# A change to a kernel

A Trainium2 kernel in raw Bass. Each change is traced through the code before it is run; then its result is given, and at the end why.

## The inputs

From the reference program:

~~~python
kernel_name = 'mk_gnn_resnorm_d4_gnn_r64_90af4f'
~~~

The reference program's inputs, by name, type and shape:

~~~text
x: float32 [50000, 128]
src: int32 [25000]
dst: int32 [25000]
edge_attr_128: float32 [25000, 128]
edge_weight: float32 [25000]
L0_gnn_weight: float32 [128, 128]
L0_gnn_bias: float32 [128]
L1_gnn_W: float32 [5, 128, 128]
L1_gnn_b: float32 [5, 128]
L1_gnn_gamma: float32 [5, 128]
L1_gnn_beta: float32 [5, 128]
L2_gnn_W: float32 [128, 128]
L2_gnn_b: float32 [128]
L2_gnn_We: float32 [128, 128]
L2_gnn_be: float32 [128]
L3_gnn_coeffs_t: float32 [3]
L3_gnn_lin_weight: float32 [3, 128, 128]
L3_gnn_lin_bias: float32 [3, 128]
L3_gnn_att_src: float32 [3, 1, 4, 32]
L3_gnn_att_dst: float32 [3, 1, 4, 32]
~~~

## The kernel

This version passes the check below. Parts that the changes do not touch are left out, as marked.

~~~python
import concourse.bass as bass
from concourse import mybir
from contextlib import ExitStack
F32, BF16, I32, U8 = mybir.dt.float32, mybir.dt.bfloat16, mybir.dt.int32, mybir.dt.uint8
ALU, ACT, AX = mybir.AluOpType, mybir.ActivationFunctionType, mybir.AxisListType
P, D = 128, 128
N, E = 50000, 25000
TE = 125
T = E // TE
GR = 4
U = 2 * GR
IT = T // U
TG = T // 2
RG = 16
NG = RG // GR
LI = T // RG
LREM = (T - LI * RG) // GR
TP = T + U
POS = T * P
NL = 5
HEADS, CH = 4, D // 4
NC_ = N // P
TAIL0 = NC_ * P
TAIL = N - TAIL0
NJ = 13
CHUNKS = NC_ // NJ
SLOTS = 3
# ... lines 28 to 31 left out
def build(nc, x0, src, dst, ea, ew, w0, b0, w1, b1, gamma, beta, w2, b2, we, be, coef, linw, linb, asrc, adst, out):
# ... lines 33 to 37 left out
    def sem(name):
        phase.append(nc.alloc_semaphore(name=name))
        return phase[-1]
# ... lines 41 to 46 left out
    def sems(name, n):
        return [sem(f"{name}{i}") for i in range(n)]
    def pool_sems(name, n):
        return [ctx.enter_context(nc.semaphore(f"{name}{i}")) for i in range(n)]
    def dram(name, shape, dt=F32):
        return nc.dram_tensor(name, shape, dt).ap()
    with ctx:
        keys_d = dram("keys_d", (T, P), U8)
        coef_d = dram("coef_d", (4, T * P))
        agg = dram("agg", (N, D))
        x1 = dram("x1", (N, D))
        x2n = dram("x2n", (N, D + 1))
        x3 = dram("x3", (N, D))
# ... lines 60 to 65 stand in the diff
        ident = sb("ident", [P, P])
        iota_i = sb("iota_i", [P, NC_ + 1], I32)
        iota_f = sb("iota_f", [P, NC_ + 1])
        iota_h = sb("iota_h", [P, NC_ + 2], mybir.dt.float16)
        part_i = sb("part_i", [P, 1], I32)
        part_f = sb("part_f", [P, 1])
        ones = sb("ones", [P, P])
        minus_half = sb("minus_half", [P, NC_ + 1])
        zcol = sb("zcol", [P, P])
        keycol = sb("keycol", [P, TP])
        wcol = sb("wcol", [P, TP])
        wccol = sb("wccol", [P, TP])
# ... lines 78 to 80 left out
        gidx = sb("gidx", [P, TP], I32)
        ends = sb("ends", [P, GR + T, 2])
        isnode0 = sb("isnode0", [P, TP])
        newseg = sb("newseg", [TG, 2, P])
# ... lines 85 to 88 left out
        G = sb("G", [P, RG, D + HEADS])
        Y = sb("Y", [P, RG, D])
        M = sb("M", [P, U, P])
        HT = sb("HT", [P, GR, P])
        OT = sb("OT", [P, GR, P])
        UT = sb("UT", [P, GR, P])
        UO = sb("UO", [P, GR, P])
# ... lines 96 to 102 left out
        wplus = sb("wplus", [P, D])
        bias = sb("bias", [P, D])
# ... lines 105 to 107 left out
        col = sb("col", [P, 8])
# ... lines 109 to 119 left out
        tt = sb("tt", [P, NJ])
        cf = sb("cf", [4, 2, GR * P])
        rows4 = sb("rows4", [4, 2 * D])
        PS = ctx.enter_context(nc.psum_tensor("PS", [P, 8, 4, P], F32))
        CAR, SUM, PA, PB, PC, ACC1, ACC2 = 0, 1, 3, 5, 7, 6, 7
        def bank(b, n=512):
            return PS[:, b, :, :].rearrange("p a b -> p (a b)")[:, 0:n]
        def steady(eng, *values):
            for v in values:
                if not isinstance(v, int):
                    eng.lower_val(v)
            eng.wait_ge(s_go, 1)
        credits = []
        def credit(s, n):
            credits.append(s)
            nc.vector.memset(note[:, len(credits) - 1:len(credits)], 0.0).then_inc(s, n)
        chain = {}
        def link(eng, name, ins):
            s, v = chain[name]
            ins.then_inc(s, 1)
            chain[name] = (s, v + 1)
            eng.wait_ge(s, v + 1)
# ... lines 142 to 155 left out
        s_ms, s_ld, s_id, s_tr, s_ky, s_tp, s_zf = (sem(n) for n in ("s_ms", "s_ld", "s_id", "s_tr", "s_ky", "s_tp", "s_zf"))
        s_tl, s_cr, s_cf, s_cs = (sem(n) for n in ("s_tl", "s_cr", "s_cf", "s_cs"))
        with nc.Block() as block:
            @block.sync
            def _(sp):
                sp.wait_ge(s_ms, 3)
                n = 0
                for g in range(2):
                    lo = g * TG * TE
                    for t_, v in ((DI, dst), (SI, src), (WF, ew)):
                        sp.dma_start(t_[:, g, 1:TE + 1],
                                     v[lo:lo + TG * TE].rearrange("(t e) -> t e", e=TE)).then_inc(s_ld, 16)
                        n += 1
                prev = dst[0:E].rearrange("(t e) -> t e", e=TE)
                with nc.allow_non_contiguous_dma(reason="one edge of each tile"):
                    sp.dma_start(DI[1:TG, 0, 0:1], prev[0:TG - 1, TE - 1:TE]).then_inc(s_ld, 16)
                    sp.dma_start(DI[:, 1, 0:1], prev[TG - 1:T - 1, TE - 1:TE]).then_inc(s_ld, 16)
                    sp.dma_start(DI[:, 0, TE + 1:TE + 2], prev[1:TG + 1, 0:1]).then_inc(s_ld, 16)
                    sp.dma_start(DI[0:TG - 1, 1, TE + 1:TE + 2], prev[TG + 1:T, 0:1]).then_inc(s_ld, 16)
# ... lines 175 to 309 left out
        hi, lo = hip[:, :, 0:T], lop[:, :, 0:T]
# ... lines 311 to 517 left out
        before = big[:, 2400:2400 + P]
# ... lines 519 to 594 left out
        def areas(widths, at=0, slots=2):
            got = []
# ... lines 597 to 614 left out
        def ln_stats(dve, V, c, s, n, st, per=2):
# ... lines 616 to 662 left out
        def norm_pass(tag, loads, V, X, xw, into, make_v, extra_x=None, pe_part=None, prelude=None,
                      pool_part=None):
            ld, vr, rdy, done, stored, st, xtra, used, ps, rooted, fix = (sems(tag + n, SLOTS) for n in (
                "_ld", "_v", "_rdy", "_x", "_st", "_s", "_xt", "_us", "_ps", "_rt", "_fx"))
            pre = sem(tag + "_pre")
            with nc.Block() as block:
                @block.sync
                def _(sp):
                    if prelude:
                        prelude[0](sp, pre)
                    for c, s, n in chunks(sp, SLOTS):
                        np_, nj = size(c)
                        sp.wait_ge(vr[s], n)
                        for buf, t, w in loads:
                            sp.dma_start(buf[s][0:np_, 0:nj, :], chunk(t, c, w)).then_inc(ld[s], 16)
                @block.vector
                def _(dve):
                    if prelude:
                        dve.wait_ge(pre, prelude[1])
                    def to_stats(c, s, n):
                        steady(dve, 16 * len(loads) * (n + 1), n)
                        dve.wait_ge(ld[s], 16 * len(loads) * (n + 1))
# ... lines 685 to 688 left out
                    if pool_part:
                        def with_variance(c, s, n):
                            to_stats(c, s, n)
                            np_, nj = size(c)
                            dve.wait_ge(st[s], 3 * n + 2)
                            nc.vector.tensor_scalar(vv[0:np_, s, 0:nj], mv[0:np_, s, 0:nj, 1], EPS, None,
                                                    ALU.add).then_inc(st[s], 1)
# ... lines 696 to 700 left out
                def _(act):
                    def root(c, s, n):
                        np_, nj = size(c)
                        steady(act, 3 * n + 3, n)
                        act.wait_ge(st[s], 3 * n + 3)
                        act.wait_ge(rdy[s], n)
                        nc.scalar.sqrt(sd[0:np_, s, 0:nj], vv[0:np_, s, 0:nj]).then_inc(rooted[s], 1)
                    def finish(c, s, n):
# ... lines 709 to 716 left out
                        act.dma_start(chunk(into, c, xw), X[s][0:np_, 0:nj, 0:xw]).then_inc(stored[s], 16)
# ... lines 718 to 738 left out
        m_sum = sem("m_sum")
        a_rel = sems("a_rel", SLOTS)
        def load_bias0(sp, pre):
            sp.dma_start(bias[:], b0.partition_broadcast(P)).then_inc(pre, 16)
        def make_x1(dve, c, s, n, used, vr):
            np_, nj = size(c)
            y, x = YA[s][0:np_, 0:nj, :], XA[s][0:np_, 0:nj, :]
            nc.vector.tensor_tensor(y, y, wide(bias, np_, nj), ALU.add).then_inc(a_rel[s], 1)
# ... lines 747 to 760 left out
        g_got, g_cp = ctx.enter_context(nc.semaphore("g_got")), sem("g_cp")
        def positions(pool):
            for t in range(T):
                pool.indirect_dma_start(gidx[:, t:t + 1], None, lastpos, bass.IndirectOffsetOnAxis(
                    ap=src_i[:, t:t + 1], axis=0)).then_inc(g_got, 16)
            pool.wait_ge(g_got, 16 * T)
            nc.gpsimd.tensor_copy(gidx[:, T:TP], gidx[:, 0:U]).then_inc(g_cp, 1)
# ... lines 768 to 772 left out
        ZB_, HZB = (PA, PA + 1), (PB, PC)
        l_w, l_wr, l_col, l_base, l_mask, l_lr, l_ch, l_row, l_sum, l_ev, l_xt, l_xc, l_yl, l_sq = (
            sem("l_" + n) for n in "w wr col base mask lr ch row sum ev xt xc yl sq".split())
        l_got = pool_sems("l_got", RG)
        l_u, l_h, l_hc, l_z, l_za, l_hz = (sems("l_" + n, 2) for n in "u h hc z za hz".split())
        l_tab = sems("l_tab", NG)
        def tab_in(k):
            return tabs[2] if k == 0 else tabs[(k + 1) % 2]
# ... lines 781 to 787 stand in the diff
            with eng.Fori(0, LI) as i:
                for q in range(NG):
                    yield i, q
# ... lines 791 to 797 stand in the diff
            return zt[:, bass.ds((U * i + GR * h) * D, GR * D)].rearrange("p (s f) -> p s f", f=D)
        def rows_of(tab, tile):
            return tab.rearrange("(p t) f -> p t f", t=T)[:, bass.ds(tile, GR), :]
# ... lines 801 to 807 stand in the diff
            stored = [16 * slot_uses(q) * round_no(l, k + 1) for q in range(NG)]
            steady(pool, *stored)
            for q in range(NG):
                pool.wait_ge(l_tab[q], stored[q])
            for t in range(T):
                if t >= RG and t % U == 0:
                    free = g0 + (t - RG) // GR + 2
                    steady(pool, free, OPS * free + 1)
                    pool.wait_ge(l_sum, free)
# ... lines 817 to 824 stand in the diff
            return zt[:, bass.ds((RG * i + GR * q) * D, GR * D)].rearrange("p (s f) -> p s f", f=D)
        def two_ahead(eng, one, two):
            for q in range(2):
                one(0, q)
            for i, q in group_loop(eng):
# ... lines 830 to 866 stand in the diff
            def scaled(i, q):
                h, f = q % 2, IT * (l - 1) + half(i, q)
                steady(act, f)
                act.wait_ge(l_h[h], f)
                nc.scalar.activation(UR[h][:], zt_of(i, q), ACT.Identity, scale=scol[:, 0:1],
                                     bias=tcol[:, 0:1]).then_inc(l_u[h], 1)
            def kept(i, q):
                h, f = q % 2, IT * (l - 1) + half(i, q)
# ... lines 875 to 878 left out
                nc.scalar.copy(HTR[h][:], zt_of(i, q)).then_inc(l_hc[h], 1)
            two_ahead(act, scaled, kept)
        def turn_dve(dve, l):
            def leaky(i, q):
                h = q % 2
                dve.wait_ge(l_u[h], IT * (l - 1) + half(i, q) + 1)
                nc.vector.scalar_tensor_tensor(zt_of(i, q), UR[h][:], 0.01, UR[h][:], ALU.mult,
                                               ALU.max).then_inc(l_h[h], 1)
            def first_state(i, q):
                h = q % 2
                dve.wait_ge(l_hz[h], IT * (l - 1) + half(i, q) + 1)
                dve.wait_ge(l_tab[q], 16 * (slot_uses(q) * round_no(l, 0) + i))
                nc.vector.tensor_tensor(group_of(Y, q), PS[:, HZB[h], :, :], wide(bias, P, GR),
                                        ALU.add).then_inc(l_ev, 1)
            two_ahead(dve, leaky, first_state)
        def turn_pe(pe, l):
# ... lines 895 to 901 stand in the diff
        def inner_act(act, l):
            for i, q in group_loop(act):
                h, n = q % 2, IT * (l - 1) + NG // 2 * i + q // 2
                steady(act, IT * l, n)
                act.wait_ge(l_hz[h], IT * l)
                act.wait_ge(l_z[h], n)
# ... lines 908 to 916 stand in the diff
            for i, q in group_loop(dve):
                h, g, tile = q % 2, g0 + NG * i + q, RG * i + GR * q
                dve.wait_ge(l_sum, g)
                for j in range(GR):
                    ins = edge_mask(tile + GR + j, GR * (1 - h) + j, wccol)
                ins.then_inc(l_mask, 1)
                if inner(l, k):
                    n = IT * (l - 1) + NG // 2 * i + q // 2
                    dve.wait_ge(l_z[h], n + 1)
                    nc.vector.tensor_tensor(zt[:, bass.ds(tile * D, GR * D)].rearrange("p (s f) -> p s f", f=D),
                                            PS[:, ZB_[h], :, :], wide(bias, P, GR), ALU.add).then_inc(l_za[h], 1)
                running_sums(dve, g, tile, 0, lambda j, q=q: G[0:1, GR * q + j, 0:D],
                             lambda jj: PS[0:1, CAR, jj, :], carry[:, 0:D], l_row, l_ch)
                nc.vector.tensor_copy(lring[:, GR * h:GR * h + GR],
                                      lastc[:, bass.ds(tile + U, GR)]).then_inc(l_lr, 1)
# ... lines 932 to 938 stand in the diff
                        dve.wait_ge(l_za[h], n + 1)
                    dve.wait_ge(l_tab[q], 16 * (slot_uses(q) * round_no(l, k + 1) + i))
                    nc.vector.tensor_tensor(group_of(Y, q), PS[:, SUM + h, :, :],
                                            zt[:, bass.ds(tile * D, GR * D)].rearrange("p (s f) -> p s f", f=D),
                                            ALU.add).then_inc(l_ev, 1)
# ... lines 944 to 951 stand in the diff
                here = ends[:, bass.ds(GR + tile + j, 1), :].rearrange("p a b -> p (a b)")
                nc.tensor.matmul(PS[:, ACC1, 0, 0:2], Y[:, GR * h + j, :], here, start=False, stop=False,
                                 skip_group_check=True)
                nc.tensor.matmul(PS[:, ACC2, 0, 0:2], SQ[h][:, j, :], here, start=False, stop=False,
                                 skip_group_check=True)
        def l1_pe(pe, l, k):
            g0 = 2 * rounds(l, k)
            last = k == NL - 1
            for i, q in group_loop(pe):
                h, g, tile = q % 2, g0 + NG * i + q, RG * i + GR * q
                gl = 2 * IT * l + NG * i + q
# ... lines 963 to 977 left out
                for j in range(GR):
                    s = GR * q + j
                    if j == 0:
                        pe.wait_ge(l_mask, g + 1)
                        if last and h == 0:
                            pe.wait_ge(l_xc, gl)
                    pe.wait_ge(l_ch, OPS * g + j + 2)
                    if last:
                        ins = nc.tensor.matmul(PS[:, PA + h, j, :], G[:, s, 0:D], M[:, GR * h + j, :],
                                               start=True, stop=True)
                        if j == GR - 1:
                            ins.then_inc(l_xt, 1)
                    ins = nc.tensor.matmul(PS[:, SUM + h, j, :], M[:, GR * h + j, :], G[:, s, 0:D],
# ... lines 991 to 1000 stand in the diff
        l_pw = sem("l_pw")
        def inverse_deviation(pool, l):
            steady(pool, NCOEF * (l - 1) + 4)
            pool.wait_ge(l_col, NCOEF * (l - 1) + 4)
            nc.gpsimd.tensor_tensor(col[:, 3:4], col[:, 1:2], minus_half[:, 0:1], ALU.pow).then_inc(l_pw, 1)
        def coefficients(dve, l):
            v = NCOEF * (l - 1)
            dve.wait_ge(l_acc, 4 * (l - 1) + 4)
            nc.vector.tensor_scalar(col[:, 0:1], PS[:, ACC1, 0, 0:1], 1.0 / N, None, ALU.mult)
            nc.vector.tensor_copy(rcol[:], PS[:, ACC1, 0, 1:2])
            nc.vector.tensor_scalar(col[:, 1:2], PS[:, ACC2, 0, 0:1], 1.0 / N, None, ALU.mult).then_inc(l_col, 1)
            dve.wait_ge(l_col, v + 1)
            nc.vector.tensor_tensor(col[:, 2:3], col[:, 0:1], col[:, 0:1], ALU.mult).then_inc(l_col, 1)
            dve.wait_ge(l_col, v + 2)
            nc.vector.tensor_tensor(col[:, 1:2], col[:, 1:2], col[:, 2:3], ALU.subtract).then_inc(l_col, 1)
            dve.wait_ge(l_col, v + 3)
            nc.vector.tensor_scalar(col[:, 1:2], col[:, 1:2], EPS, None, ALU.add).then_inc(l_col, 1)
            dve.wait_ge(l_pw, l)
            nc.vector.tensor_tensor(scol[:], col[:, 3:4], gb[:, 0, bass.ds(l - 1, 1)], ALU.mult).then_inc(l_col, 1)
            dve.wait_ge(l_col, v + 5)
            nc.vector.tensor_tensor(col[:, 2:3], col[:, 0:1], scol[:], ALU.mult).then_inc(l_col, 1)
            dve.wait_ge(l_col, v + 6)
            nc.vector.tensor_tensor(tcol[:], gb[:, 1, bass.ds(l - 1, 1)], col[:, 2:3], ALU.subtract).then_inc(l_col, 1)
# ... lines 1024 to 1028 left out
        s_gb, l_rb, l_fin = sem("s_gb"), sem("l_rb"), sem("l_fin")
        with nc.Block() as block:
            @block.sync
            def _(sp):
                with nc.allow_non_contiguous_dma(reason="ten short columns"):
                    sp.dma_start(gb[:, 0, :], gamma.rearrange("l f -> f l")).then_inc(s_gb, 16)
                    sp.dma_start(gb[:, 1, :], beta.rearrange("l f -> f l")).then_inc(s_gb, 16)
                def layer(l):
                    if isinstance(l, int):
                        wl, bl = w1[l], b1[l]
                    else:
# ... lines 1040 to 1061 stand in the diff
            @block.vector
            def _(dve):
                last_segments(dve, wccol)
                nc.vector.memset(carry[:], 0.0).then_inc(l_ch, 1)
                nc.vector.tensor_copy(lring[:], lastc[:, 0:U]).then_inc(l_lr, 2)
                for j in range(GR):
                    ins = edge_mask(j, j, wccol)
                ins.then_inc(l_mask, 1)
                dve.wait_ge(s_gb, 32)
                def layer(l):
                    if isinstance(l, int):
                        link(dve, "dve", nc.vector.tensor_scalar(mcol[:], PS[:, ACC1, 0, 0:1], 1.0 / N, None, ALU.mult))
                        nc.vector.tensor_scalar(HT[:, 0, :], ones[:], mcol[:, 0:1], None, ALU.mult).then_inc(l_base, 1)
                        dve.wait_ge(l_w, 32)
                        nc.vector.tensor_tensor(wplus[:], wmat[:], ident[:], ALU.add).then_inc(l_wr, 1)
# ... lines 1077 to 1101 stand in the diff
                link(dve, "dve", nc.vector.tensor_tensor(col[:, 4:5], col[:, 4:5], tcol[:], ALU.add))
                link(dve, "dve", nc.vector.tensor_scalar(col[:, 5:6], col[:, 4:5], 0.01, None, ALU.mult))
                link(dve, "dve", nc.vector.tensor_tensor(col[:, 4:5], col[:, 4:5], col[:, 5:6], ALU.max))
                nc.vector.tensor_scalar(HT[:, 0, :], ones[:], col[:, 4:5], None, ALU.mult).then_inc(l_rb, 1)
                dve.wait_ge(l_fin, 1)
                nc.vector.tensor_copy(row_a[:], PS[:, PB, 0, :])
            @block.scalar
# ... lines 1109 to 1116 stand in the diff
                        inner_act(act, l)
                    last_act(act, l)
                over_layers(act, layer)
            @block.tensor
            def _(pe):
                def layer(l):
                    if isinstance(l, int):
# ... lines 1124 to 1137 stand in the diff
                                                 skip_group_check=True).then_inc(l_acc, 1)
                        l1_pe(pe, l, k)
                    for a in (ACC1, ACC2):
                        nc.tensor.matmul(PS[:, a, 0, 0:2], zcol[:], ones[:, 0:2], start=False, stop=True,
                                         skip_group_check=True).then_inc(l_acc, 1)
                over_layers(pe, layer)
                pe.wait_ge(l_rb, 1)
                nc.tensor.matmul(PS[:, PB, 0, :], HT[:, 0, :], ident[:], start=True, stop=True).then_inc(l_fin, 1)
# ... lines 1146 to 1151 left out
        def norm_column(act, c, s, n, xtra):
            np_, nj = size(c)
            steady(act)
            nc.scalar.copy(X2[s][0:np_, 0:nj, D], columns(nsrc, c)).then_inc(xtra[s], 1)
        norm_pass("B", [(XB, x1, D)], VB, X2, D + 1, x2n, make_x2, extra_x=norm_column)
        end_phase()
        CW = 2 * D
        CMB = big[:, 0:U * CW].rearrange("p (s f) -> p s f", f=CW)
        at = U * CW
# ... lines 1161 to 1169 left out
        c_w, c_one, c_lc, c_idx, c_lr, c_mask, c_ch, c_row, c_sum, c_evac, c_cnt, c_root, c_inv, c_wm, c_t, c_y = (
            sem("c_" + n) for n in "w one lc idx lr mask ch row sum evac cnt root inv wm t y".split())
        c_got, c_put, c_ea = pool_sems("c_got", U), pool_sems("c_put", U), sems("c_ea", 2)
# ... lines 1173 to 1175 left out
        with nc.Block() as block:
            @block.sync
            def _(sp):
                sp.dma_start(W2, w2).then_inc(c_w, 16)
                sp.dma_start(WE, we).then_inc(c_w, 16)
                sp.dma_start(BE, be.partition_broadcast(P)).then_inc(c_w, 16)
                sp.wait_ge(c_one, 1)
                with sp.Fori(0, IT) as i:
                    for h in range(2):
                        sp.wait_ge(c_ch, OPS * (2 * i + h))
                        sp.dma_start(CMB[1:TE + 1, GR * h:GR * h + GR, D:2 * D],
                                     ea[bass.ds((U * i + GR * h) * TE, GR * TE), :]
                                     .rearrange("(j p) f -> p j f", p=TE)).then_inc(c_ea[h], 16)
            @block.gpsimd
            def _(pool):
                last_node = pool.to_reg(N - 1)
                def gather(i, h):
                    g = 2 * i + h
                    for j in range(GR * h, GR * h + GR):
# ... lines 1195 to 1197 left out
                        pool.indirect_dma_start(G[:, j, 0:D + 1], None, x2n, bass.IndirectOffsetOnAxis(
                            ap=ridx[:, j:j + 1], axis=0)).then_inc(c_got[j], 16)
# ... lines 1200 to 1218 left out
            def _(dve):
# ... lines 1220 to 1236 left out
                def normed(i, h):
# ... lines 1238 to 1244 left out
                    nc.vector.tensor_copy(ridx[:, js], src_i[:, bass.ds(U * i + U + GR * h, GR)]).then_inc(c_idx, 1)
# ... lines 1246 to 1336 left out
        DX = D + 2 * HEADS
        X2L, YL, VC, X3, O3 = areas([D + 1, D, D, D, DX])
        at = 2 * NJ * (4 * D + 1 + DX)
# ... lines 1340 to 1797 left out
~~~

## The check

Each version is built for the chip and then run in the instruction-level simulator with its race detector on. The run must end, and the outputs must be finite and agree with the reference within bounds. A version can fail by a data race, a semaphore race, a deadlock, NaN or inf, wrong values, a read of memory that it has not written, or a refusal by the build. The simulator fills memory that was never written with NaN and refuses most reads of bytes that still belong to an earlier tile. The race detector takes semaphore waits and drains, with what follows from them, as order. Queue order serves between TensorE's matmuls and transposes, except in the row-tile case below; on another engine it does not order a compute instruction's write after an earlier compute instruction's read, whatever the distance. It also counts as data races, when nothing orders them, two engines on one PSUM bank and 32-partition quadrant, reads included; two matmuls from different row tiles of one tiling mode into one bank and quadrant; and two Pool instructions in which different Q7 cores both read or both write the same 16 partitions, the cores being counted from each operand's start partition. A wait on an engine's compute instruction covers its earlier compute instructions. Most reads of SBUF or PSUM bytes last written under another tensor's name are refused, padding included.

## Change 1, to the kernel above

~~~diff
--- before.py
+++ after.py
@@ -60,6 +60,8 @@
         xt_d = dram("xt_d", (N, D + HEADS))
         ad_d = dram("ad_d", (N, HEADS))
         lastpos = dram("lastpos", (N, 1), I32)
+        pair_d = dram("pair_d", (T * P, 2))
+        hi_d = dram("hi_d", (TG, P), U8)
         tabs = [dram(f"tab{i}", (POS, D)) for i in range(3)]
         big = sb("big", [P, T * (D + HEADS)])
         keyrow = sb("keyrow", [P, TP * P], U8)
@@ -781,7 +783,7 @@
         def tab_out(k):
             return tabs[2] if k < 0 else tabs[k % 2]
         def round_no(l, k):
-            return l * NL + k - 1
+            return (l - 1) * NL + k
         def slot_uses(q):
             return LI + (1 if q < LREM else 0)
         def group_loop(eng):
@@ -791,7 +793,7 @@
             for q in range(LREM):
                 yield LI, q
         def rounds(l, k):
-            return (l * NL + k - 1) * IT
+            return ((l - 1) * NL + k) * IT
         def group_of(ring, h):
             return ring[:, GR * h:GR * h + GR, :]
         def zt_group(i, h):
@@ -801,7 +803,7 @@
         def l1_store(sp, l, k):
             n0 = rounds(l, k + 1)
             for i, q in group_loop(sp):
-                sp.wait_ge(l_ev, 2 * n0 + NG * i + q + 1)
+                sp.wait_ge(l_ev, 2 * n0 + NG * i + q + 2)
                 sp.dma_start(rows_of(tab_out(k), RG * i + GR * q), group_of(Y, q)).then_inc(l_tab[q], 16)
         def l1_gather(pool, l, k):
             g0 = 2 * rounds(l, k)
@@ -817,8 +819,7 @@
                     pool.wait_ge(l_ch, OPS * free + 1)
                 pool.indirect_dma_start(G[:, t % RG, 0:D], None, tab_in(k), bass.IndirectOffsetOnAxis(
                     ap=gidx[:, t:t + 1], axis=0)).then_inc(l_got[t % RG], 16)
-        l_rows, l_cfz = sem("l_rows"), sem("l_cfz")
-        l_cf, l_ou = sems("l_cf", 2), sems("l_ou", 2)
+        l_rows = sem("l_rows")
         def half(i, q):
             return NG // 2 * i + q // 2
         def zt_of(i, q):
@@ -830,37 +831,262 @@
                 if not (isinstance(i, int) and i == LI):
                     one(i + (q + 2) // NG, (q + 2) % NG)
                 two(i, q)
-        def start_sp(sp):
-            def load(i, q):
-                sp.wait_ge(l_ou[q % 2], half(i, q))
-                sp.dma_start(cf[:, q % 2, :], coef_d[:, bass.ds((RG * i + GR * q) * P, GR * P)]).then_inc(l_cf[q % 2], 16)
-            def store(i, q):
-                sp.wait_ge(l_ev, NG * i + q + 1)
-                sp.dma_start(rows_of(tab_out(0), RG * i + GR * q), group_of(Y, q)).then_inc(l_tab[q], 16)
-            two_ahead(sp, load, store)
-        def start_pe(pe):
+        flatY, flatG = Y[:].rearrange("p s f -> p (s f)"), G[:].rearrange("p s f -> p (s f)")
+        HALF = TG // 2
+        OHQ = 4
+        def bank2(b):
+            return PS[:, 2 * b:2 * b + 2, :, :].rearrange("p b s c -> p b (s c)")[:, :, 0:2 * T]
+        EC = ends[:, GR:GR + T, 0].rearrange("p (g t) -> p g t", g=2)
+        OH = big[:, 0:TG * P].rearrange("p (t e) -> p t e", e=P)
+        LOH = big[:, TG * P:TG * P + TG * T // 2].bitcast(BF16).rearrange("p (t n) -> p t n", n=T)
+        at = TG * P + TG * T // 2
+        HIR = big[:, at:at + TG * P // 4].bitcast(U8)
+        at += TG * P // 4
+        CT = big[:, at:at + 2 * T]
+        QF, QI, REST, HAS, GF = (flatG[:, T * k:T * k + T] for k in range(5))
+        QI = QI.bitcast(I32)
+        LOF = flatG[:, 5 * T:6 * T]
+        G2 = flatG[:, 8 * T:9 * T].bitcast(I32)
+        SELP = [v.rearrange("p (j k n) -> p j k n", j=2, k=2) for v in (
+            flatG[:, 0:4 * T], flatG[:, 4 * T:8 * T], flatY[:, 4 * T:8 * T])]
+        GS = flatY[:, 0:2 * T].rearrange("p (t k) -> p t k", k=2)
+        WV = flatY[:, 2 * T:4 * T].rearrange("p (k t) -> p k t", k=2)
+        rowbuf = cf[0:1].rearrange("p h f -> p (h f)")
+        tile_keep = rowbuf[:, 0:T]
+        run = rowbuf[:, T:3 * T + 2].rearrange("p (k t) -> p k t", k=2)
+        AB = UT[0:TG].rearrange("p s f -> p (s f)").rearrange("p (g i k) -> p g i k", g=2, k=2)
+        SAD = UO[0:TG].rearrange("p s f -> p (s f)").rearrange("p (k g i) -> p k g i", k=2, g=2)
+        KPS, KP = (OT[0:TG].rearrange("p s f -> p (s f)")[:, 2 * P * b:2 * P * b + 2 * P]
+                   .rearrange("p (g i) -> p g i", g=2) for b in range(2))
+        A5 = KPS
+        HI8 = HT[0:TG, 1, 0:P // 4].bitcast(U8)
+        tail = HT[0:TG, 2, 0:6].rearrange("p (k g) -> p k g", g=2)
+        cin1 = HT[0:TG, 2, 8:12].rearrange("p (k g) -> p k g", g=2)
+        C3 = big[:, T * P:T * P + 3 * T].rearrange("p (k t) -> p k t", k=3)
+        GP = flatG[:, 0:9 * T].rearrange("p (m k t) -> p m k t", m=3, k=3)
+        part12 = HT[:, 3, 0:12]
+        all12 = HT[:, 3, 16:28]
+        rcols = HT[:, 3, 32:36]
+        rr = HT[:, 3, 40:49].rearrange("p (m k) -> p m k", m=3)
+        r1s = HT[:, 3, 52:55]
+        s12 = HT[:, 3, 56:60]
+        (o_ld, o_ab, o_st, o_idx, o_got, o_hi, o_h8, o_hr, o_oh, o_ct, o_tb, o_pg, o_tt, o_v, o_vt, o_tl, o_cr,
+         o_co, o_cs, o_c3, o_sm, o_ex, o_rt, o_rd) = (
+            sem("o_" + n) for n in ("ld ab st idx got hi h8 hr oh ct tb pg tt v vt tl cr co cs c3 sm ex rt rd").split())
+        o_cf = sems("o_cf", NG)
+        SR = NL - 1
+        def scalars_sp(sp):
+            for k, row in enumerate((0, 2)):
+                sp.dma_start(SAD[:, k, :, :], coef_d[row, :].rearrange("(g t i) -> t g i", g=2, i=P)).then_inc(o_ld, 16)
+            sp.wait_ge(o_ab, 1)
+            table = pair_d.rearrange("(g t i) k -> t g (i k)", g=2, i=P)
+            rows_ab = AB.rearrange("p g i k -> p g (i k)")
+            sp.dma_start(table, rows_ab).then_inc(o_st, 16)
+            sp.wait_ge(o_h8, 1)
+            sp.dma_start(hi_d, HI8).then_inc(o_hr, 16)
+            sp.wait_ge(o_hr, 16)
+            sp.dma_start(HIR, hi_d.rearrange("t i -> (t i)").partition_broadcast(P)).then_inc(o_hr, 16)
+            for r in range(1, SR):
+                sp.wait_ge(o_ab, r + 1)
+                sp.dma_start(table, rows_ab).then_inc(o_st, 16)
+            sp.wait_ge(o_co, 1)
+            for k, v in enumerate((A5, SAD[:, 0, :, :], SAD[:, 1, :, :])):
+                sp.dma_start(coef_d[k, :].rearrange("(g t i) -> t g i", g=2, i=P), v).then_inc(o_cs, 16)
+            sp.wait_ge(o_cs, 48)
+            for g in range(T // GR):
+                q = g % NG
+                if g >= NG:
+                    sp.wait_ge(o_ex, g - NG + 1)
+                sp.dma_start(Y[0:3, GR * q:GR * q + GR, :], coef_d[0:3, GR * g * P:GR * (g + 1) * P]
+                             .rearrange("k (s f) -> k s f", f=P)).then_inc(o_cf[q], 16)
+        def scalars_pool(pool):
+            pool.wait_ge(o_idx, 1)
+            for r in range(SR):
+                pool.wait_ge(o_st, 16 * (r + 1))
+                for t in range(TG, T):
+                    pool.indirect_dma_start(GS[:, t, :], None, pair_d, bass.IndirectOffsetOnAxis(
+                        ap=G2[:, t:t + 1], axis=0)).then_inc(o_got, 16)
+        def scalars_dve(dve):
+            e = slice(1, TE + 1)
+            dve.wait_ge(o_ld, 32)
+            for k in range(2):
+                ins = nc.vector.tensor_copy(AB[:, :, :, k], SAD[:, k, :, :])
+            ins.then_inc(o_ab, 1)
+            link(dve, "dve", nc.vector.tensor_copy(GF, gidx[:, 0:T]))
+            link(dve, "dve", nc.vector.tensor_scalar(QF, GF, 1.0 / T, None, ALU.mult))
+            link(dve, "dve", nc.vector.tensor_copy(QI, QF))
+            link(dve, "dve", nc.vector.tensor_copy(QF, QI))
+            link(dve, "dve", nc.vector.scalar_tensor_tensor(REST, QF, -float(T), GF, ALU.mult, ALU.add))
+            link(dve, "dve", nc.vector.tensor_scalar(HAS, REST, 0.0, None, ALU.is_lt))
+            link(dve, "dve", nc.vector.tensor_tensor(QF, QF, HAS, ALU.subtract))
+            link(dve, "dve", nc.vector.tensor_scalar(HAS, REST, float(T), None, ALU.is_ge))
+            link(dve, "dve", nc.vector.tensor_tensor(QF, QF, HAS, ALU.add))
+            nc.vector.memset(col[:, 7:8], 0.0).then_inc(o_hi, 1)
+            link(dve, "dve", nc.vector.scalar_tensor_tensor(LOF, QF, -float(T), GF, ALU.mult, ALU.add))
+            nc.vector.scalar_tensor_tensor(G2, LOF, float(P), QF, ALU.mult, ALU.add).then_inc(o_idx, 1)
+            dve.wait_ge(o_hi, 2)
+            nc.vector.tensor_copy(HI8, PS[0:TG, 4, 0, :]).then_inc(o_h8, 1)
+            dve.wait_ge(o_tb, 1)
+            nc.vector.tensor_copy(CT.rearrange("p (s t) -> p s t", s=4), PS[:, 7, :, 0:TG]).then_inc(o_ct, 1)
+            nc.vector.tensor_tensor(LOH, iota_f[:, 0:T].unsqueeze(1).to_broadcast([P, TG, T]),
+                                    LOF[:, 0:TG].unsqueeze(2).to_broadcast([P, TG, T]), ALU.is_equal)
+            link(dve, "dve", nc.vector.tensor_scalar(KPS[:, :, e], newseg[:, :, e], -1.0, 1.0, ALU.mult, ALU.add))
+            for g in range(2):
+                nc.vector.tensor_tensor_scan(KP[:, g, e], KPS[:, g, e], zcol[0:TG, e], 1.0, ALU.mult, ALU.add)
+            link(dve, "dve", nc.vector.tensor_reduce(tail[:, 2, :], KPS[:, :, e], AX.X, ALU.min))
+            nc.vector.memset(run[:, :, 0:1], 0.0).then_inc(o_tl, 1)
+            dve.wait_ge(o_cr, 1)
+            link(dve, "dve", nc.vector.tensor_copy(tile_keep, bank(5)[0:1, 0:T]))
+            dve.wait_ge(o_hr, 32)
+            w = TG // OHQ
+            for c in range(OHQ):
+                nc.vector.tensor_scalar(OH[:, w * c:w * c + w, :].rearrange("p t e -> p (t e)"),
+                                        HIR[:, w * P * c:w * P * (c + 1)], part_f[:, 0:1], None,
+                                        ALU.is_equal).then_inc(o_oh, 1)
+            def picked(r, n):
+                dve.wait_ge(o_pg, HALF * r + n + 1)
+                b = (HALF * r + n) % 3
+                if HALF * r + n >= 3:
+                    dve.wait_ge(o_rd, HALF * r + n - 2)
+                nc.vector.tensor_tensor(
+                    SELP[b], bank2(n % 2).rearrange("p j (k n) -> p j k n", k=2),
+                    LOH[:, 2 * n:2 * n + 2, :].unsqueeze(2).to_broadcast([P, 2, 2, T]), ALU.mult).then_inc(o_tt, 1)
+            def added(r, n):
+                dve.wait_ge(o_tt, HALF * r + n + 1)
+                nc.vector.tensor_reduce(GS[:, 2 * n:2 * n + 2, :], SELP[(HALF * r + n) % 3], AX.X, ALU.add).then_inc(o_rd, 1)
+            for r in range(SR):
+                for n in range(HALF):
+                    picked(r, n)
+                    if n:
+                        added(r, n - 1)
+                added(r, HALF - 1)
+                for g in range(2):
+                    ts = slice(TG * g, TG * g + TG)
+                    if g:
+                        dve.wait_ge(o_got, 16 * TG * (r + 1))
+                    else:
+                        link(dve, "dve", nc.vector.memset(col[:, 7:8], 0.0))
+                    nc.vector.tensor_tensor(WV[:, :, ts], GS[:, ts, :].rearrange("p t k -> p k t"),
+                                            wccol[:, ts].unsqueeze(1).to_broadcast([P, 2, TG]),
+                                            ALU.mult).then_inc(o_v, 1)
+                dve.wait_ge(o_vt, r + 1)
+                for k in range(2):
+                    for g in range(2):
+                        ins = nc.vector.tensor_tensor_scan(AB[:, g, e, k], KPS[:, g, e], PS[0:TG, 4, 2 * k + g, e],
+                                                           0.0, ALU.mult, ALU.add)
+                link(dve, "dve", ins)
+                nc.vector.tensor_copy(tail[:, 0:2, :], AB[:, :, TE, :].rearrange("p g k -> p k g")).then_inc(o_tl, 1)
+                dve.wait_ge(o_cr, 2 * r + 2)
+                for k in range(2):
+                    ins = nc.vector.tensor_tensor_scan(run[:, k, 1:T + 1], tile_keep, bank(5)[0:1, T * k:T * k + T],
+                                                       0.0, ALU.mult, ALU.add)
+                ins.then_inc(o_tl, 1)
+                dve.wait_ge(o_cr, 2 * r + 3)
+                link(dve, "dve", nc.vector.tensor_copy(cin1.rearrange("p k g -> p (k g)"), PS[0:TG, 6, 0, 0:4]))
+                for k in range(2):
+                    for g in range(2):
+                        ins = nc.vector.scalar_tensor_tensor(AB[:, g, e, k], KP[:, g, e], cin1[:, k, g:g + 1],
+                                                             AB[:, g, e, k], ALU.mult, ALU.add)
+                ins.then_inc(o_ab, 1)
+                dve.wait_ge(o_ab, r + 2)
+                for k in range(2):
+                    nc.vector.tensor_tensor(SAD[:, k, :, e], SAD[:, k, :, e], AB[:, :, e, k], ALU.add)
+                if r < SR - 1:
+                    dve.wait_ge(o_tb, r + 2)
+                    nc.vector.tensor_copy(CT.rearrange("p (s t) -> p s t", s=4), PS[:, 7, :, 0:TG]).then_inc(o_ct, 1)
+            nc.vector.tensor_copy(A5, AB[:, :, :, 0]).then_inc(o_co, 1)
+            dve.wait_ge(o_c3, 1)
+            link(dve, "dve", nc.vector.tensor_tensor(
+                C3.rearrange("p k (g t) -> p k g t", g=2),
+                PS[:, 4:6, :, :].rearrange("p b s c -> p (b s) c")[:, 0:6, 0:TG].rearrange("p (k g) c -> p k g c", g=2),
+                EC.unsqueeze(1).to_broadcast([P, 3, 2, TG]), ALU.mult))
+            for m in range(3):
+                ins = nc.vector.tensor_tensor(GP[:, m, :, :], C3[:, m, :].unsqueeze(1).to_broadcast([P, 3, T]), C3,
+                                              ALU.mult)
+            link(dve, "dve", ins)
+            nc.vector.tensor_reduce(part12[:, 0:3], C3, AX.X, ALU.add)
+            nc.vector.tensor_reduce(part12[:, 3:12].rearrange("p (m k) -> p m k", m=3), GP, AX.X, ALU.add)
+            nc.vector.memset(col[:, 7:8], 0.0).then_inc(o_sm, 1)
+            dve.wait_ge(o_rt, 1)
+            nc.vector.tensor_copy(all12, PS[:, 4, 0, 0:12])
+            link(dve, "dve", nc.vector.tensor_copy(rcols[:, 0:3], PS[:, 4, 1, 0:3]))
+            nc.vector.tensor_tensor(r1s, rcols[:, 0:3], all12[:, 0:3], ALU.mult)
+            link(dve, "dve", nc.vector.tensor_tensor(rr, rcols[:, 0:3].unsqueeze(2).to_broadcast([P, 3, 3]),
+                                                     rcols[:, 0:3].unsqueeze(1).to_broadcast([P, 3, 3]), ALU.mult))
+            link(dve, "dve", nc.vector.tensor_tensor(rr, rr, all12[:, 3:12].rearrange("p (m k) -> p m k", m=3),
+                                                     ALU.mult))
+            for k in range(2):
+                nc.vector.tensor_reduce(s12[:, k:k + 1], r1s, AX.X, ALU.add)
+                nc.vector.tensor_reduce(s12[:, 2 + k:3 + k], rr.rearrange("p m k -> p (m k)"), AX.X, ALU.add)
+            nc.vector.memset(col[:, 7:8], 0.0).then_inc(o_sm, 1)
+        def scalars_pe(pe):
+            def to_columns():
+                for k in range(2):
+                    for g in range(2):
+                        ins = nc.tensor.transpose(PS[:, 7, 2 * k + g, 0:TG], AB[:, g, :, k], ident[0:TG, 0:TG])
+                ins.then_inc(o_tb, 1)
+            pe.wait_ge(o_ab, 1)
+            to_columns()
+            pe.wait_ge(o_hi, 1)
+            nc.tensor.transpose(PS[0:TG, 4, 0, :], QF[:, 0:TG], ident[:]).then_inc(o_hi, 1)
+            pe.wait_ge(o_tl, 1)
             pe.wait_ge(l_rows, 1)
-            for i, q in group_loop(pe):
-                h = q % 2
-                pe.wait_ge(l_cf[h], 16 * half(i, q) + 16)
-                if not isinstance(i, int) or NG * i + q >= 2:
-                    pe.wait_ge(l_ev, NG * i + q - h)
-                    pe.wait_ge(l_cfz, NG * i + q - h)
-                for b, cols in ((SUM, slice(0, D)), (PA, slice(D, 2 * D))):
-                    for j in range(GR):
-                        ins = nc.tensor.matmul(PS[:, b + h, j, :], cf[:, h, P * j:P * j + P], rows4[:, cols],
-                                               start=True, stop=True)
-                ins.then_inc(l_ou[h], 1)
-        def start_dve(dve):
-            for i, q in group_loop(dve):
-                dve.wait_ge(l_ou[q % 2], half(i, q) + 1)
-                dve.wait_ge(l_tab[q], 16 * i)
-                nc.vector.tensor_copy(group_of(Y, q), PS[:, SUM + q % 2, :, :]).then_inc(l_ev, 1)
-        def start_act(act):
-            for i, q in group_loop(act):
-                steady(act, half(i, q) + 1)
-                act.wait_ge(l_ou[q % 2], half(i, q) + 1)
-                nc.scalar.copy(zt_of(i, q), PS[:, PA + q % 2, :, :]).then_inc(l_cfz, 1)
+            for g in range(2):
+                ins = nc.tensor.matmul(bank(5)[0:1, TG * g:TG * g + TG], tail[:, 2, g:g + 1], ident[0:TG, 0:TG],
+                                       start=True, stop=True)
+            ins.then_inc(o_cr, 1)
+            for r in range(SR):
+                pe.wait_ge(o_ct, r + 1)
+                for n in range(HALF):
+                    pe.wait_ge(o_oh, (2 * n + 1) * OHQ // TG + 1)
+                    if HALF * r + n >= 2:
+                        pe.wait_ge(o_tt, HALF * r + n - 1)
+                    for j in range(2):
+                        ins = nc.tensor.matmul(bank2(n % 2)[:, j, :], OH[:, 2 * n + j, :], CT, start=True, stop=True)
+                    ins.then_inc(o_pg, 1)
+                for g in range(2):
+                    pe.wait_ge(o_v, 2 * r + g + 1)
+                    for k in range(2):
+                        ins = nc.tensor.transpose(PS[0:TG, 4, 2 * k + g, :], WV[:, k, TG * g:TG * g + TG], ident[:])
+                ins.then_inc(o_vt, 1)
+                pe.wait_ge(o_tl, 2 * r + 2)
+                for k in range(2):
+                    for g in range(2):
+                        ins = nc.tensor.matmul(bank(5)[0:1, T * k + TG * g:T * k + TG * g + TG], tail[:, k, g:g + 1],
+                                               ident[0:TG, 0:TG], start=True, stop=True)
+                ins.then_inc(o_cr, 1)
+                pe.wait_ge(o_tl, 2 * r + 3)
+                for k in range(2):
+                    for g in range(2):
+                        ins = nc.tensor.matmul(PS[0:TG, 6, 0, 2 * k + g:2 * k + g + 1],
+                                               run[:, k, TG * g:TG * g + TG], ones[0:1, 0:1], start=True, stop=True)
+                ins.then_inc(o_cr, 1)
+                if r < SR - 1:
+                    pe.wait_ge(o_ab, r + 2)
+                    to_columns()
+            pe.wait_ge(o_co, 1)
+            for k, v in enumerate((A5, SAD[:, 0, :, :], SAD[:, 1, :, :])):
+                for g in range(2):
+                    s = 2 * k + g
+                    ins = nc.tensor.transpose(PS[:, 4 + s // 4, s % 4, 0:TG], v[:, g, :], ident[0:TG, 0:TG])
+            ins.then_inc(o_c3, 1)
+            pe.wait_ge(o_sm, 1)
+            nc.tensor.matmul(PS[:, 4, 0, 0:12], ones[:], part12, start=True, stop=True)
+            nc.tensor.transpose(PS[:, 4, 1, 0:3], rows4[0:3, 0:D], ident[0:3, 0:3]).then_inc(o_rt, 1)
+            pe.wait_ge(o_sm, 2)
+            nc.tensor.matmul(PS[:, ACC1, 0, 0:2], ident[:], s12[:, 0:2], start=True, stop=True).then_inc(l_acc, 2)
+            nc.tensor.matmul(PS[:, ACC2, 0, 0:2], ident[:], s12[:, 2:4], start=True, stop=True).then_inc(l_acc, 2)
+            for g in range(T // GR):
+                q = g % NG
+                pe.wait_ge(o_cf[q], 16 * (g // NG) + 16)
+                if g >= NG:
+                    pe.wait_ge(l_xc, g - NG + 1)
+                nc.tensor.matmul(bank(q), rows4[0:3, 0:D], Y[0:3, GR * q:GR * q + GR, :].rearrange("p s f -> p (s f)"),
+                                 start=True, stop=True).then_inc(o_ex, 1)
+        def scalars_act(act):
+            for g in range(T // GR):
+                act.wait_ge(o_ex, g + 1)
+                nc.scalar.copy(zt_of(g // NG, g % NG), PS[:, g % NG, :, :]).then_inc(l_xc, 1)
         def turn_act(act, l):
             steady(act, 2 * IT * l)
             act.wait_ge(l_xc, 2 * IT * l)
@@ -895,7 +1121,7 @@
             for i, q in group_loop(pe):
                 h = q % 2
                 pe.wait_ge(l_hc[h], 2 * IT * (l - 1) + half(i, q) + 1)
-                pe.wait_ge(l_ev, 2 * rounds(l, 0) + NG * i + q - 1)
+                pe.wait_ge(l_ev, 2 * rounds(l, 0) + NG * i + q)
                 for j in range(GR):
                     ins = nc.tensor.matmul(PS[:, HZB[h], j, :], HTR[h][:, j, :], wplus[:], start=True, stop=True)
                 ins.then_inc(l_hz[h], 1)
@@ -908,9 +1134,9 @@
                 nc.scalar.copy(HTR[h][:], zt[:, bass.ds((RG * i + GR * q) * D, GR * D)]
                                .rearrange("p (s f) -> p s f", f=D)).then_inc(l_hc[h], 1)
         def got_before(l, k, slot):
-            return (LI + (1 if slot < GR * LREM else 0)) * (NL * l + k - 1)
+            return (LI + (1 if slot < GR * LREM else 0)) * (NL * (l - 1) + k)
         def inner(l, k):
-            return k == 0 and not isinstance(l, int)
+            return k == 0
         def l1_dve(dve, l, k):
             g0 = 2 * rounds(l, k)
             last = k == NL - 1
@@ -932,7 +1158,7 @@
                 dve.wait_ge(l_sum, g + 1)
                 if last:
                     nc.vector.tensor_copy(group_of(Y, h), PS[:, SUM + h, :, :]).then_inc(l_yl, 1)
-                    dve.wait_ge(l_yl, 2 * IT * l + NG * i + q + 1)
+                    dve.wait_ge(l_yl, 2 * IT * (l - 1) + NG * i + q + 1)
                     nc.vector.tensor_tensor(SQ[h][:], group_of(Y, h), group_of(Y, h), ALU.mult).then_inc(l_sq, 1)
                 else:
                     if inner(l, k):
@@ -944,8 +1170,8 @@
         def last_act(act, l):
             with act.Fori(0, IT) as i:
                 for h in range(2):
-                    steady(act, 2 * (IT * l + i) + h + 1)
-                    act.wait_ge(l_xt, 2 * (IT * l + i) + h + 1)
+                    steady(act, 2 * (IT * (l - 1) + i) + h + 1)
+                    act.wait_ge(l_xt, 2 * (IT * (l - 1) + i) + h + 1)
                     nc.scalar.copy(zt_group(i, h), PS[:, PA + h, :, :]).then_inc(l_xc, 1)
         def node_sums(pe, tile, h):
             for j in range(GR):
@@ -991,10 +1217,10 @@
                                            start=True, stop=True)
                 ins.then_inc(l_sum, 1)
                 if last:
-                    pe.wait_ge(l_sq, gl)
+                    pe.wait_ge(l_sq, gl - 2 * IT)
                     node_sums(pe, tile - GR, 1 - h)
             if last:
-                pe.wait_ge(l_sq, 2 * IT * (l + 1))
+                pe.wait_ge(l_sq, 2 * IT * l)
                 node_sums(pe, T - GR, 1)
         l_acc, l_m = sem("l_acc"), sem("l_m")
         NCOEF = 7
@@ -1040,22 +1266,25 @@
                         wl = w1.rearrange("l i o -> (l i) o")[bass.ds(l * D, D), :]
                         bl = b1[bass.ds(l, 1), :].rearrange("a f -> (a f)")
                     if not isinstance(l, int):
-                        sp.wait_ge(l_ev, 2 * rounds(l, 0))
+                        sp.wait_ge(l_ev, 2 * rounds(l, 0) + 1)
                     sp.dma_start(wmat[:], wl).then_inc(l_w, 16)
                     sp.dma_start(bias[:], bl.partition_broadcast(P)).then_inc(l_w, 16)
                     if isinstance(l, int):
-                        start_sp(sp)
-                    for k in range(1 if isinstance(l, int) else -1, NL - 1):
+                        scalars_sp(sp)
+                        return
+                    for k in range(-1, NL - 1):
                         l1_store(sp, l, k)
                 over_layers(sp, layer)
                 for q in range(NG):
-                    sp.wait_ge(l_tab[q], 16 * slot_uses(q) * (NL * NL - 1))
+                    sp.wait_ge(l_tab[q], 16 * slot_uses(q) * (NL - 1) * NL)
             @block.gpsimd
             def _(pool):
                 def layer(l):
-                    if not isinstance(l, int):
-                        inverse_deviation(pool, l)
-                    for k in range(1 if isinstance(l, int) else 0, NL):
+                    if isinstance(l, int):
+                        scalars_pool(pool)
+                        return
+                    inverse_deviation(pool, l)
+                    for k in range(NL):
                         l1_gather(pool, l, k)
                 over_layers(pool, layer)
                 inverse_deviation(pool, NL)
@@ -1077,25 +1306,22 @@
                         dve.wait_ge(l_m, 2)
                         nc.vector.tensor_copy(row_a[:], PS[:, PB, 0, :])
                         link(dve, "dve", nc.vector.tensor_copy(row_b[:], PS[:, PB, 1, :]))
-                        nc.vector.tensor_tensor(col[0:4, 4:5], ident[0:4, 2:3], ident[0:4, 3:4], ALU.add)
                         nc.vector.tensor_scalar(rows4[:, 0:D], row_b[0:4, :], ident[0:4, 0:1], None, ALU.mult)
                         link(dve, "dve", nc.vector.tensor_scalar(rows4[:, D:2 * D], row_a[0:4, :], ident[0:4, 1:2],
                                                                  None, ALU.mult))
                         link(dve, "dve", nc.vector.tensor_tensor(rows4[:, 0:D], rows4[:, 0:D], rows4[:, D:2 * D],
                                                                  ALU.add))
-                        nc.vector.scalar_tensor_tensor(rows4[:, 0:D], bias[0:4, :], col[0:4, 4:5], rows4[:, 0:D],
-                                                       ALU.mult, ALU.add)
-                        nc.vector.scalar_tensor_tensor(rows4[:, D:2 * D], bias[0:4, :], ident[0:4, 3:4],
-                                                       rows4[:, D:2 * D], ALU.mult, ALU.add).then_inc(l_rows, 1)
-                        start_dve(dve)
-                        dve.wait_ge(l_cfz, 2 * IT)
+                        nc.vector.scalar_tensor_tensor(rows4[:, 0:D], bias[0:4, :], ident[0:4, 2:3], rows4[:, 0:D],
+                                                       ALU.mult, ALU.add).then_inc(l_rows, 1)
+                        scalars_dve(dve)
+                        credit(l_ev, 1)
                     else:
                         coefficients(dve, l)
                         dve.wait_ge(l_w, 32 * l + 32)
                         nc.vector.tensor_tensor(wplus[:], wmat[:], ident[:], ALU.add).then_inc(l_wr, 1)
                         turn_dve(dve, l)
-                    for k in range(1 if isinstance(l, int) else 0, NL):
-                        l1_dve(dve, l, k)
+                        for k in range(NL):
+                            l1_dve(dve, l, k)
                 over_layers(dve, layer)
                 coefficients(dve, NL)
                 link(dve, "dve", nc.vector.tensor_tensor(col[:, 4:5], rcol[:], scol[:], ALU.mult))
@@ -1109,8 +1335,9 @@
             def _(act):
                 def layer(l):
                     if isinstance(l, int):
-                        start_act(act)
-                    if not isinstance(l, int):
+                        scalars_act(act)
+                        return
+                    else:
                         steady(act, NCOEF * l)
                         act.wait_ge(l_col, NCOEF * l)
                         turn_act(act, l)
@@ -1124,14 +1351,15 @@
                         pe.wait_ge(l_wr, 1)
                         pe.wait_ge(l_base, 1)
                         nc.tensor.matmul(PS[:, PB, 0, :], HT[:, 0, :], wmat[:], start=True, stop=True).then_inc(l_m, 1)
-                        nc.tensor.matmul(PS[:, PB, 1, :], HT[:, 0, :], wplus[:], start=True,
+                        nc.tensor.matmul(PS[:, PB, 1, :], HT[:, 0, :], ident[:], start=True,
                                          stop=True).then_inc(l_m, 1)
-                        start_pe(pe)
+                        scalars_pe(pe)
+                        return
                     else:
                         steady(pe, l + 1)
                         pe.wait_ge(l_wr, l + 1)
                         turn_pe(pe, l)
-                    for k in range(1 if isinstance(l, int) else 0, NL):
+                    for k in range(NL):
                         if k == NL - 1:
                             for a in (ACC1, ACC2):
                                 nc.tensor.matmul(PS[:, a, 0, 0:2], zcol[:], ones[:, 0:2], start=True, stop=False,
~~~

### Trace

1. Hunks in order.
- New DRAM `pair_d` (25600×2) and `hi_d` (100×128, U8).
- `round_no` and `rounds` are rebased to `(l-1)*NL+k`; the `l1_store` wait gains 1.
- `l_cfz`, `l_cf`, `l_ou` and the `start_*` functions go. In come `scalars_*`: views over `big`, `G`, `Y`, `cf`, `HT`, `OT`, `UT`, `UO`; banks 0–7; 24 `o_` semaphores and `o_cf[4]`.
- `turn_pe`'s `l_ev` wait gains 1; `got_before`, `inner`, `l_yl`, `l_xt` and `l_sq` are rebased.
- Layer 0 calls the scalar code and returns on SP, Pool, ACT and PE; on DVE it ends with `credit(l_ev, 1)`. `rows4` becomes three rows; the final `l_tab` total is changed.

2. Sizes. T=200, TG=100, IT=25, NG=4, HALF=50. `big` holds 200*132=26400 words: OH 12800, LOH 10000, HIR 3200, CT 400, in total 26400, exactly full. `C3` takes 25600..26200. `G` has 2112 words; `GP` ends at 1800 and `G2` is 1600..1800. `Y` has 2048: GS to 400, WV to 800, the third SELP to 1600. `rowbuf` has 1024: 200 plus 402. AB, SAD and KPS+KP are 512 words each. All fit.

3. Rebased counts. `l_ev` takes 50 per round for `first_state` and k=0..3, so 250 per layer, and `2*rounds(l,0)=250*(l-1)`. With the credit, event g of the first turn gives g+2, which is `+ 2` in the store. `turn_pe` at g needs event g-2, value g: the new wait. SP's refill of `wmat` at l=2 waits 251: 250 events plus the credit. At l=1 it waits 1, from the credit, issued after DVE took `l_m` 2 and read `bias`. The stores are 5 rounds times 4 layers, `(NL-1)*NL`. `l_acc` gets 2+2 in layer 0, so `coefficients(1)` finds 4 and `coefficients(NL)` finds 20. `l_xc` gets T//GR=50=`2*IT`, so `turn_act` at l=1 and `gl` keep their bases. `l_yl` and `l_sq` no longer count in layer 0: `gl - 2*IT` and `2*IT*l` agree. Lines 963-977 are left out; the printed PE wait `OPS * g + j + 2` on `l_ch` comes from DVE after the evacuation of g-1, so reuse of a SUM bank does not depend on them.

4. Opening. Can PE and DVE block each other? DVE gives `o_ab` 1, memsets `o_hi` to 1, gives `o_idx`, waits `o_hi` 2. PE takes `o_ab` 1, transposes to bank 7 (`o_tb` 1), takes `o_hi` 1, transposes QF to bank 4 (`o_hi` 2), waits `o_tl` 1. DVE copies HI8, takes `o_tb` 1, makes CT, LOH and KPS, sets `o_tl` 1, waits `o_cr` 1, which PE gives after `l_rows`, already incremented. SP stores `hi_d`, waits 16, broadcasts to HIR; DVE waits 32. No cycle. Bank 5 is also PB, but `l_rows` follows DVE's reads of `row_a` and `row_b`.

5. Reused words of G. SELP[0] covers QF, SELP[1] covers LOF and GF. Does `picked(0,0)` write while PE reads QF? DVE took `o_hi` 2 first. LOH's read of LOF and the G2 instruction's read of QF precede the KPS `link`, whose wait covers them. G2 lies at 8T, outside both SELPs; GP overwrites it only after the last `o_got` wait.

6. Selection loop. PE at n waits `o_oh` at `(2n+1)*4//100+1`: n=0 gives 1, n=12 (tile 25) gives 2, n=49 gives 4; chunks are 25 tiles. Bank pairs alternate 0–1 and 2–3; PE waits `o_tt >= n-1`, that is, picked n-2 is finished. SELP[n%3] is rewritten after `o_rd >= n-2`, the reduce of n-3. In r=1, n=0 these are `o_tt` 49 and `o_rd` 48: right again. The TensorTensor patterns have three free dimensions and one PSUM input, within the limit of one such input in the Trainium skill's PSUM page.

7. A round r.
- Pool gathers 100 columns after `o_st` 16(r+1). DVE waits 1600(r+1), the full total, so no partial count is relied on.
- The next store of AB needs `o_ab` r+2, which comes after those gathers: `pair_d` is not overwritten early.
- The scan overwrites AB after `o_vt` (PE's bank-7 reads of AB precede it on its queue) and after `o_got` (SP's read of AB is finished).
- `o_tl` runs 1, 2r+2, 2r+3; `o_cr` the same. r=3 ends at 9 and 9, matching PE's loop.
- Bank 4 is rewritten after the next `o_v`, bank 5 after the next `o_tl`, bank 6 after the next run scan, each behind DVE's reads.
- GS is rewritten by DVE after `o_vt`, by Pool after the next `o_st`.
- In-place `AB` reads `cin1` after its link; the SAD adds wait for `o_ab` r+2.

8. Is the result right? `gidx` = p*T+tile; the corrected quotient is p, LOF is tile, G2=tile*128+p, matching the layout `(g t i)`. OH selects the partition, LOH the tile; columns k*200+g*100+t of CT match `(k n)`. Keep-scan plus carry `run[t]` times KP is the segmented sum. The recurrence printed is s'=A s+z with s0=h+z, and the last round omits z: the output is A^5 h plus the sum of A^j z for j=1..5. With rows 0 and 2 as A's first image, four rounds leave A^5 in AB and the sums in SAD, which pair with base, base·W and bias. That reading of rows 0 and 2 fits the removed lines; their producer is left out. Columns 0, 126 and 127 of AB are never updated; gathered padding meets `wccol`, whose fill is also left out.

9. Closing part. `coef_d` is rewritten after `o_co`; the earlier loads were waited for by `o_ld` 32. `o_cs` 48 precedes the Y loads. Slot q is reloaded after `o_ex` g-3. `bank(q)` is rewritten after `l_xc` g-3. Product `rows4^T @ Y` gives [feature, position], as `zt` needs, since the last round writes G^T M. C3's mask zeroes non-nodes; moments go through `ones`, and `s12` columns 0:2 and 2:4 fill ACC1 and ACC2. C3 over HIR and CT: HIR's reads were covered by links, CT's by `o_pg`. ACT writes `zt` after `o_ex`, behind the PE reads of OH and the DVE reads of LOH.

10. Question: is `o_got = sem(...)`, where other gathers use `pool_sems`, a fault? The helpers differ in lifetime, and the phase end is left out; nothing printed forbids it, the Trainium skill does not say. The size of `note` for one more credit is also unseen.

11. Weighing. No printed line leaves an unordered access, a short count or an illegal operand. The riskiest new access is the scan's write over AB while SP's store and PE's transposes may still read it; `dve.wait_ge(o_got, 16 * TG * (r + 1))` and `dve.wait_ge(o_vt, r + 1)` close it. What remains is the unseen phase end, the credit column and the meaning of the coefficient rows. The forecast is a pass.

Verdict before the run: it passes the check (chance of passing: 77 in 100).

### Result

The version passed the check. It also gave the right result on a Trainium2 chip.

## Why change 1 passed

A near version failed with a semaphore race:

~~~text
SemaphoreRace: PE (I-13998) waits for semaphore $188 o_cf >= 16, which can be met by SP (I-2705) (incremented it to 16) and also by SP (I-2708) (incremented it to 64): on hardware the wait may pass after either.
~~~

From that version to this one:

~~~diff
--- before.py
+++ after.py
@@ -872,6 +872,7 @@
         s12 = HT[:, 3, 56:60]
         (o_ld, o_ab, o_st, o_idx, o_got, o_hi, o_h8, o_hr, o_oh, o_ct, o_tb, o_pg, o_tt, o_v, o_vt, o_tl, o_cr,
-         o_co, o_cs, o_c3, o_sm, o_ex, o_cf, o_rt, o_rd) = (
-            sem("o_" + n) for n in ("ld ab st idx got hi h8 hr oh ct tb pg tt v vt tl cr co cs c3 sm ex cf rt rd").split())
+         o_co, o_cs, o_c3, o_sm, o_ex, o_rt, o_rd) = (
+            sem("o_" + n) for n in ("ld ab st idx got hi h8 hr oh ct tb pg tt v vt tl cr co cs c3 sm ex rt rd").split())
+        o_cf = sems("o_cf", NG)
         SR = NL - 1
         def scalars_sp(sp):
@@ -898,5 +899,5 @@
                     sp.wait_ge(o_ex, g - NG + 1)
                 sp.dma_start(Y[0:3, GR * q:GR * q + GR, :], coef_d[0:3, GR * g * P:GR * (g + 1) * P]
-                             .rearrange("k (s f) -> k s f", f=P)).then_inc(o_cf, 16)
+                             .rearrange("k (s f) -> k s f", f=P)).then_inc(o_cf[q], 16)
         def scalars_pool(pool):
             pool.wait_ge(o_idx, 1)
@@ -1078,5 +1079,5 @@
             for g in range(T // GR):
                 q = g % NG
-                pe.wait_ge(o_cf, 16 * g + 16)
+                pe.wait_ge(o_cf[q], 16 * (g // NG) + 16)
                 if g >= NG:
                     pe.wait_ge(l_xc, g - NG + 1)
~~~

The easiest place to break was the closing expansion, where SP keeps up to four loads into `Y` in flight, one per slot. For g=0..3 nothing holds SP back: `if g >= NG` starts the waits at g=4.

In the near version all four loads incremented one `o_cf`, and PE waited `16 * g + 16`. The message shows the result: the wait for 16 can be met by I-2705, which took the count to 16, and also by I-2708, which took it to 64. So 16 did not name the load of g=0.

The rule comes from the message and from the DMA page of the Trainium skill: a DMA's sixteen increments finish independently, so two DMAs in flight need a semaphore each, one per slot, when a wait counts only the first of them. On a chip the near version could likely read a partly landed slot (not run).

Here `.then_inc(o_cf[q], 16)` and `pe.wait_ge(o_cf[q], 16 * (g // NG) + 16)` give each slot its own count. One load per slot is outstanding: at g=4 SP waits `o_ex` >= 1, which the matmul of g=0 gives after PE took `o_cf[0]` >= 16. The last, g=49, uses slot 1 and count 208.

The trace in hindsight. The forecast was right.

Steps 3, 4, 6 and 7 carried it; the recounts agree (250 events per layer, 251 for the refill, 9 and 9 at r=3, 1600(r+1)).

The gap is in step 9: "Slot q is reloaded after `o_ex` g-3" is true, but that the count belongs to the slot, which the near version lacked, is never named. Step 7 applied the same thought to `o_got` only.

Step 8 rested on the unseen producer of the coefficient rows and the fill of `wccol`, step 10 on the unseen phase end and the size of `note`. The pass settles these doubts for the simulator, and the correct chip run supports the values.

To carry over. When a change adds a ring of DMA loads, count how many can be in flight on one semaphore before the first consumer wait; where a wait counts only some of them, give each slot its own, and check that a slot's reload waits for a consumer that already took that slot's full count.
